# A change to a kernel

A Trainium2 kernel in raw Bass. Each change is traced through the code before it is run; then its result is given, and at the end why.

## The inputs

From the reference program:

~~~python
kernel_name = 'mk_adaln_attn_ffn_d1_seqx_r8_65ba74'
~~~

The reference program's inputs, by name, type and shape:

~~~text
x: float32 [4, 256, 256]
fside_BxSxS_0: float32 [4, 256, 256]
cond_512: float32 [4, 64]
L0_cond_w: float32 [256]
L0_cond_u: float32 [256]
L0_attn_Wq: float32 [256, 2048]
L0_attn_Wk: float32 [256, 512]
L0_attn_Wv: float32 [256, 512]
L0_attn_Wg: float32 [2048, 4]
L0_attn_Wd: float32 [512, 4]
L0_attn_Wo: float32 [2048, 256]
L0_cond2_w: float32 [256]
L0_cond2_u: float32 [256]
L0_ffn_gate_weight: float32 [64, 256]
L0_ffn_gate_up_weights: float32 [64, 256, 192]
L0_ffn_down_weights: float32 [64, 96, 256]
~~~

## The kernel

This version passes the check below. Parts that the changes do not touch are left out, as marked.

~~~python
from contextlib import ExitStack
import numpy as np
import concourse.bass as bass
from concourse import mybir
ALU = mybir.AluOpType
ACT = mybir.ActivationFunctionType
AX = mybir.AxisListType
F32 = mybir.dt.float32
F32R = mybir.dt.float32r
P = 128
KIB = 1024
BIG = float(2.0 ** 100)
FLT_MIN = float(np.finfo(np.float32).tiny)
FLT_BIG = 3.0e38
EXP_CAP = 30.0
SIG_CAP = 88.0
BANK = 512
def adaln_attn_ffn(nc, x, side, cond, w1, u1, Wq, Wk, Wv, Wg, Wd, Wo, w2, u2, gate_w, gate_up, down, out):
    NB, T, C = x.shape
    NT = NB * T
    CC = C // P
    TB = T // P
    NTB = NT // P
    KV = Wg.shape[1]
    HD = P
    H = Wq.shape[1] // HD
    G = H // KV
    NE, _, I2 = gate_up.shape
    I = I2 // 2
    TD = cond.shape[1]
    TOPK = 8
    SCALE = float(HD) ** -0.5
    NU = NB * KV
    EG = 4
    NG = NE // EG
    FK = EG * I // P
    HALF = NT // 2
    STEPS = 2 * FK
    assert C == 256 and T == 256 and G == 4 and EG * I == FK * P and HALF == BANK
    bias_d = nc.dram_tensor("bias_rows", [NB, KV, T], F32, kind="Internal").ap()
    empty_d = nc.dram_tensor("empty_rows", [NB, KV, T], F32, kind="Internal").ap()
    comb_d = nc.dram_tensor("combine_rows", [NE, NT], F32, kind="Internal").ap()
    with ExitStack() as ctx:
        slab_base = [0]
        slab = ctx.enter_context(nc.sbuf_tensor("slab", [P, 206 * KIB // 4], F32))
        base = nc.sbuf_base - 206 * KIB
        def at(name, shape, off, dt=F32):
            return nc.alloc_sbuf_tensor_at(name, shape, dt, offset=base + off)
        def sem(name):
            return ctx.enter_context(nc.semaphore(name))
        ps = ctx.enter_context(nc.psum_tensor("ps", [P, 8, BANK], F32))
        o = 0
        def take(n):
            nonlocal o
            r = o
            o += n
            return r
# ... lines 58 to 62 left out
        so = [small]
        def tiny(name, shape):
            n = int(np.prod(shape[1:])) * 4
            t = at(name, shape, so[0])
            so[0] += (n + 31) // 32 * 32
            assert so[0] <= small + 2 * KIB
            return t
# ... lines 70 to 77 left out
        rsum = tiny("rsum", [P, 2, 2 * G])
        rinv = tiny("rinv", [P, 2, 2 * G])
        wgd = tiny("wgd", [P, CC, 2 * KV])
        gd = tiny("gd", [P, TB, 2 * KV])
# ... lines 82 to 133 left out
        x_tm = at("x_tm", [P, NTB, C], r3 + 8 * KIB)
        lg0 = [at(f"lg0_{i}", [P, G, P], r3 + 6 * KIB * i) for i in range(2)]
        lg1 = [at(f"lg1_{i}", [P, G, T], r3 + 6 * KIB * i + 2 * KIB) for i in range(2)]
        oT = at("oT", [P, G, T], r3 + 12 * KIB)
        gw_rows = at("gw_rows", [NE, C], row_off)
# ... lines 139 to 176 left out
        rtop = at("rtop", [P, NTB, TOPK], take(256))
        rs8 = at("rs8", [P, NTB], take(32))
        ri8 = at("ri8", [P, NTB], take(32))
        osb = at("osb", [P, NTB, C], take(8 * KIB))
        assert o <= 206 * KIB, o / KIB
        ld_side, ld_x = [sem("ld_side0"), sem("ld_side1")], [sem("ld_x0"), sem("ld_x1")]
        ld_cond, ld_wu, ld_gw, ld_wg, ld_wq, ld_wkv, ld_wo = (
            sem(n) for n in ("ld_cond", "ld_wu", "ld_gw", "ld_wg", "ld_wq", "ld_wkv", "ld_wo"))
        ident_ready = sem("ident_ready")
        turned = sem("turned")
        turned_dve = sem("turned_dve")
        turned_act = sem("turned_act")
        tf_sum = sem("tf_sum")
        tf_ready = sem("tf_ready")
        dec_ready = sem("dec_ready")
        wkv_hi, wkv_lo = sem("wkv_hi"), sem("wkv_lo")
        wq_hi, wq_lo = sem("wq_hi"), sem("wq_lo")
        dve_seq = sem("dve_seq")
        act_seq = sem("act_seq")
        cond_in = sem("cond_in")
        cond_exp = sem("cond_exp")
        cond_uv = sem("cond_uv")
        cond_scan = sem("cond_scan")
        cond_sum = sem("cond_sum")
        h_full, h_hi, h_lo = sem("h_full"), sem("h_hi"), sem("h_lo")
        proj_done, proj_hi, proj_lo = sem("proj_done"), sem("proj_hi"), sem("proj_lo")
        gate_exp = sem("gate_exp")
        bias_ready = sem("bias_ready")
        empty_ready = sem("empty_ready")
        rows_stored = sem("rows_stored")
        bm_loaded = [sem("bm_loaded0"), sem("bm_loaded1")]
        em_loaded = [sem("em_loaded0"), sem("em_loaded1")]
        bm_ready = sem("bm_ready")
        scores, logits, exps, recips, norms = (sem(n) for n in ("scores", "logits", "exps", "recips", "norms"))
        pt_done, pt_hi, pt_lo = sem("pt_done"), sem("pt_hi"), sem("pt_lo")
        ot_done, ot_copied = sem("ot_done"), sem("ot_copied")
        out_done, x_added = sem("out_done"), sem("x_added")
        gu_loaded = [sem("gu_loaded0"), sem("gu_loaded1")]
        w_hi, w_lo = sem("w_hi"), sem("w_lo")
        sig2_ready, h2_full, h2_hi, h2_lo = sem("sig2_ready"), sem("h2_full"), sem("h2_hi"), sem("h2_lo")
        rt_logits, rt_shift, rt_exp, rt_comb, rt_turned, rt_copied, rt_stored = (
            sem(n) for n in ("rt_logits", "rt_shift", "rt_exp", "rt_comb", "rt_turned", "rt_copied", "rt_stored"))
        gw_hi, gw_lo = sem("gw_hi"), sem("gw_lo")
        wb_first = [[sem(f"wb_first{h}{j}") for j in range(FK)] for h in range(2)]
        wb_loaded = [sem(f"wb_loaded{j}") for j in range(FK)]
        u_ready = sem("u_ready")
        gu_done, silu_done, a_ready, a_hi, a_lo, dn_done = (
            sem(n) for n in ("gu_done", "silu_done", "a_ready", "a_hi", "a_lo", "dn_done"))
        y_ready, y_turned, y_copied, stored = (sem(n) for n in ("y_ready", "y_turned", "y_copied", "stored"))
        def round_projs(u):
            b, n = divmod(u, KV)
            r = [("Q", u + 2, i) for i in range(2)] if u + 2 < NU else []
            if b + 1 < NB and n == 0:
                r += [("G", b + 1, 0), ("K", b + 1, 0), ("K", b + 1, 1)]
            if b + 1 < NB and n == 1:
                r += [("B", b + 1, 0), ("V", b + 1, 0), ("V", b + 1, 1)]
            return r
        first_projs = [("G", 0, 0), ("K", 0, 0), ("K", 0, 1), ("V", 0, 0), ("V", 0, 1), ("B", 0, 0),
                       ("Q", 0, 0), ("Q", 0, 1), ("Q", 1, 0), ("Q", 1, 1)]
        order = {}
        for j in first_projs + [j for u in range(NU) for j in round_projs(u)]:
            order[j] = len(order)
        jobs = [(0, 0), (0, 1), (0, 2), (1, 0), (0, 3), (1, 1), (1, 2), (1, 3)]
        job_no = {j: i for i, j in enumerate(jobs)}
        PARTS = 5
        round_jobs = [(c, b, part) for c, b in jobs[2:] for part in range(PARTS)]
        def round_parts(u):
            return round_jobs[2 * u:2 * u + 1], round_jobs[2 * u + 1:2 * u + 2]
        startup = ([("side", 0, 0), ("side", 0, 1), ("x", 0, 0), ("x", 0, 1), ("side", 1, 0), ("side", 1, 1),
                    ("wu", 0, 0), ("x", 1, 0), ("x", 1, 1), ("gw", 0, 0)]
                   + [("wq", m, 0) for m in range(H // 2)] + [("wv", m, 0) for m in range(KV // 2)] + [("wgd", 0, 0)])
        by_dve = ("side", "wu")
        def emptied_before(k):
            d = sum(s[0] in by_dve for s in startup[:k])
            return d, k - d
        out_banks = (0, 2, 4, 5)
        block = ctx.enter_context(nc.Block())
        @block.sync
        def _(sp):
            tm = lambda a, q: a.rearrange("b (j p) c -> p (b j) c", p=P)[:, 4 * q:4 * q + 4, :]
            sp.dma_start(side_tm[:, 0:4, :], tm(side, 0)).then_inc(ld_side[0], 16)
            sp.dma_start(x_tm[:, 0:4, :], tm(x, 0)).then_inc(ld_x[0], 16)
            sp.dma_start(cond_b[:], cond.rearrange("(o b) d -> o (b d)", o=1).to_broadcast([P, NB * TD])).then_inc(ld_cond, 16)
            for i, v in enumerate((w1, u1, w2, u2)):
                sp.dma_start(wu_rows[2 * i:2 * i + 2, :], v.rearrange("(a p) -> a p", p=P)).then_inc(ld_wu, 16)
            sp.dma_start(side_tm[:, 4:8, :], tm(side, 1)).then_inc(ld_side[1], 16)
            sp.dma_start(x_tm[:, 4:8, :], tm(x, 1)).then_inc(ld_x[1], 16)
            sp.dma_start(wk_raw[:], Wk.rearrange("(a p) n -> p a n", p=P)).then_inc(ld_wkv, 16)
            sp.dma_start(wv_raw[:], Wv.rearrange("(a p) n -> p a n", p=P)).then_inc(ld_wkv, 16)
            sp.dma_start(wq_raw[:], Wq.rearrange("(a p) n -> p a n", p=P)).then_inc(ld_wq, 16)
            sp.dma_start(gw_rows[:], gate_w).then_inc(ld_gw, 16)
            sp.dma_start(wg_sb[:], Wg.rearrange("(p m) n -> p m n", p=P)).then_inc(ld_wg, 16)
            sp.dma_start(wd_sb[:], Wd.rearrange("(p m) n -> p m n", p=P)).then_inc(ld_wg, 16)
            sp.dma_start(wo_sb[:], Wo.rearrange("(m p) n -> p m n", p=P)).then_inc(ld_wo, 16)
            for b in range(NB):
                sp.wait_ge(proj_hi, order[("B", b, 0)] + 1)
                sp.dma_start(bias_d[b].rearrange("n (t p) -> (n t) p", p=P), brow[:]).then_inc(rows_stored, 16)
                sp.wait_ge(empty_ready, b + 1)
                sp.dma_start(empty_d[b].rearrange("n (t p) -> (n t) p", p=P), erow[:]).then_inc(rows_stored, 16)
                sp.wait_ge(rows_stored, 32 * (b + 1))
                if b >= 2:
                    sp.wait_ge(logits, 3 * KV * (b - 1))
                    sp.wait_ge(ot_done, 2 * KV * (b - 1))
                else:
                    sp.wait_ge(turned, len(startup))
                row = lambda d, n: d[b:b + 1, :, 0:n].to_broadcast([P, KV, n])
                sp.dma_start(bm1[b % 2][:], row(bias_d, T)).then_inc(bm_loaded[b % 2], 16)
                sp.dma_start(bm0[b % 2][:], row(bias_d, P)).then_inc(bm_loaded[b % 2], 16)
                if b < 2:
                    sp.wait_ge(wq_lo, KV)
                sp.dma_start(emp[b % 2][:].bitcast(F32), row(empty_d, P)).then_inc(em_loaded[b % 2], 16)
            def load_raw(g, par):
                sp.dma_start(gu_raw[par][:], gate_up[bass.ds(g * EG, EG)].rearrange("e (a p) n -> p e a n", p=P)).then_inc(gu_loaded[par], 16)
                sp.dma_start(dn_raw[par][:], down.rearrange("e i c -> (e i) c")[bass.ds(g * (EG * I), EG * I), :].rearrange("(f p) c -> p f c", p=P)).then_inc(gu_loaded[par], 16)
            def load_wb(g):
                for j in range(FK):
                    sp.wait_ge(a_ready, g * STEPS - STEPS + FK + j + 1)
                    load_rows(g, j, 0, NT, wb_loaded[j])
            def load_rows(g, j, t0, t1, done):
                e0, r0 = divmod(j * P, I)
                n0 = I - r0
                for e, p0, p1 in ((e0, 0, n0), (e0 + 1, n0, P)):
                    sp.dma_start(wb[j][p0:p1, t0:t1], comb_d[bass.ds(g * EG + e, 1), t0:t1].to_broadcast([p1 - p0, t1 - t0])).then_inc(done, 16)
            sp.wait_ge(proj_lo, len(order))
            load_raw(0, 0)
            load_raw(1, 1)
            for h in range(2):
                sp.wait_ge(rt_copied, h + 1)
                ts = slice(h * HALF, (h + 1) * HALF)
                sp.dma_start(comb_d[:, ts], combT[:, ts]).then_inc(rt_stored, 16)
                sp.wait_ge(rt_stored, 16 * (h + 1))
                for j in range(FK):
                    load_rows(0, j, h * HALF, (h + 1) * HALF, wb_first[h][j])
            with sp.Fori(1, NG // 2) as pp:
                sp.wait_ge(w_lo, pp * 6 - 3)
                load_raw(pp * 2, 0)
                load_wb(pp * 2 - 1)
                sp.wait_ge(w_lo, pp * 6)
                load_raw(pp * 2 + 1, 1)
                load_wb(pp * 2)
            load_wb(NG - 1)
            for i in range(4):
                sp.wait_ge(y_copied, i + 1)
                sp.dma_start(tm(out, 0)[:, 0:2, :] if i == 0 else out.rearrange("b (j p) c -> p (b j) c", p=P)[:, 2 * i:2 * i + 2, :],
                             osb[:, 2 * i:2 * i + 2, :]).then_inc(stored, 16)
            sp.wait_ge(stored, 64)
        @block.gpsimd
        def _(pool):
            nc.gpsimd.memset(ident[:], 0.0).then_inc(ident_ready, 1)
            pool.wait_ge(ident_ready, 1)
            nc.gpsimd.affine_select(out=ident[:], in_=ident[:], compare_op=ALU.not_equal, fill=1.0, base=0,
                                    pattern=[[-1, P]], channel_multiplier=1).then_inc(ident_ready, 1)
            def f32(a):
                return a.bitcast(F32)
            def cond_products(job):
                n = job_no[job]
                b = job[1]
                pool.wait_ge(cond_exp, n + 1)
                nc.gpsimd.tensor_tensor(eukv[:], euk[:], vT[:, :, b * T:(b + 1) * T], ALU.mult).then_inc(cond_uv, 1)
            def cond_sums(job):
                n = job_no[job]
                pool.wait_ge(cond_scan, n + 1)
                pool.wait_ge(cond_uv, n + 1)
                nc.gpsimd.tensor_tensor(nf[:], nf[:], eukv[:], ALU.add).then_inc(cond_sum, 1)
                nc.gpsimd.tensor_tensor(df[:], df[:], euk[:], ALU.add).then_inc(cond_sum, 1)
            def masks(b):
                pool.wait_ge(bm_loaded[b % 2], 32 * (b // 2 + 1))
                for m in (bm0[b % 2][:], bm1[b % 2][:, :, P:T]):
                    nc.gpsimd.affine_select(out=m, in_=m, compare_op=ALU.is_ge, fill=BIG, base=0,
                                            pattern=[[0, KV], [-1, P]], channel_multiplier=1).then_inc(bm_ready, 1)
            def normalise(u):
                pool.wait_ge(recips, u + 1)
                for lg, c in ((lg0, 0), (lg1, 1)):
                    t = lg[u % 2]
                    w = t.shape[2]
                    nc.gpsimd.tensor_tensor(t[:], t[:], rinv[:, u % 2, c * G:c * G + G].unsqueeze(2).to_broadcast([P, G, w]),
                                            ALU.mult).then_inc(norms, 1)
            def wq_low(n):
                pool.wait_ge(wq_hi, n + 1)
                w = slice(n * G * HD, (n + 1) * G * HD)
                nc.gpsimd.tensor_tensor(wql[:, :, w], wq_raw[:, :, w], f32(wqh[:, :, w]), ALU.subtract).then_inc(wq_lo, 1)
            cond_products((0, 0))
            pool.wait_ge(wkv_hi, 1)
            nc.gpsimd.tensor_tensor(wkl[:], wk_raw[:], f32(wkh[:]), ALU.subtract).then_inc(wkv_lo, 1)
            cond_sums((0, 0))
            pool.wait_ge(wkv_hi, 2)
            nc.gpsimd.tensor_tensor(wvl[:], wv_raw[:], f32(wvh[:]), ALU.subtract).then_inc(wkv_lo, 1)
            wq_low(0)
            wq_low(1)
            cond_products((0, 1))
            masks(0)
            cond_sums((0, 1))
            wq_low(2)
            wq_low(3)
            normalise(0)
            for u in range(NU):
                b, n = divmod(u, KV)
                if u + 1 < NU:
                    normalise(u + 1)
                for slot in round_parts(u):
                    for c, jb, part in slot:
                        if part == 0:
                            cond_products((c, jb))
                        if part == 2:
                            cond_sums((c, jb))
                if n == 1 and b + 1 < NB:
                    masks(b + 1)
            def split_lo(g, par):
                for j in range(CC):
                    pool.wait_ge(w_hi, g * 3 + (j + 1))
                    src = gu_raw[par][:, :, j, :].rearrange("p e (s i) -> p s e i", s=2)
                    hi = f32(guh[par][:, j]).rearrange("p s (e i) -> p s e i", e=EG)
                    lo = gul[par][:, j].rearrange("p s (e i) -> p s e i", e=EG)
                    for s in range(2):
                        ins = nc.gpsimd.tensor_tensor(lo[:, s], src[:, s], hi[:, s], ALU.subtract)
                    ins.then_inc(w_lo, 1)
                pool.wait_ge(w_hi, g * 3 + 3)
                nc.gpsimd.tensor_tensor(dnl[par][:], dn_raw[par][:], f32(dnh[par][:]), ALU.subtract).then_inc(w_lo, 1)
            split_lo(0, 0)
            split_lo(1, 1)
            with pool.Fori(1, NG // 2) as pp:
                split_lo(pp * 2, 0)
                split_lo(pp * 2 + 1, 1)
        @block.scalar
        def _(act):
            seq = [0]
            def link(ins):
                seq[0] += 1
                ins.then_inc(act_seq, 1)
                act.wait_ge(act_seq, seq[0])
            def bank_of(k):
                return ps[:, k % 8, :]
            copy = lambda o_, i_, s=1.0: nc.scalar.activation(o_, i_, ACT.Copy, scale=s)
            def empty_startup(k):
                what, a, c = startup[k]
                act.wait_ge(turned, k + 1)
                p = bank_of(k)
                if what == "x":
                    s_ = slice(a * BANK, (a + 1) * BANK)
                    act.wait_ge(turned, k + 1)
                    copy(xT[:, c, s_], p)
                    return nc.scalar.activation(sig[:, c, s_], p, ACT.Sigmoid)
                if what == "gw":
                    return copy(gwT[:], p[:, 0:CC * NE].rearrange("p (c e) -> p c e", c=CC))
                if what == "wq":
                    return copy(wT[:, 2 * a:2 * a + 2, :], p.rearrange("p (m c) -> p m c", m=2))
                if what == "wv":
                    return copy(wvT[:, 2 * a:2 * a + 2, :], p.rearrange("p (m c) -> p m c", m=2))
                return copy(wgd[:], p[:, 0:CC * 2 * KV].rearrange("p (c e) -> p c e", c=CC))
            def proj_hi_part(j):
                kind, i, h = j
                k = order[j]
                act.wait_ge(proj_done, k + 1)
                p = ps[:, k % 2, :]
                if kind == "Q":
                    if i == 0 and h == 0:
                        act.wait_ge(wkv_lo, 2)
                    copy(qh[:, 2 * h:2 * h + 2, :], p.rearrange("p (m t) -> p m t", m=2), -SCALE).then_inc(proj_hi, 1)
                elif kind == "K":
                    if i == 1 and h == 0:
                        act.wait_ge(turned, len(startup))
                    copy(kh[i % 2][:, 2 * h:2 * h + 2, :], p.rearrange("p (m t) -> p m t", m=2)).then_inc(proj_hi, 1)
                elif kind == "V":
                    copy(vh[i % 2][:, h, :], p).then_inc(proj_hi, 1)
                elif kind == "G":
                    copy(gd[:], p[:, 0:TB * 2 * KV].rearrange("p (t e) -> p t e", t=TB)).then_inc(proj_hi, 1)
                    act.wait_ge(proj_lo, k + 1)
                    nc.scalar.activation(gs[:], ge[:], ACT.Exp).then_inc(gate_exp, 1)
                else:
                    if i > 0:
                        act.wait_ge(rows_stored, 32 * i)
                    copy(brow[:], p[0:8, 0:P]).then_inc(proj_hi, 1)
            def cond_exps(job):
                act.wait_ge(cond_in, job_no[job] + 1)
                nc.scalar.activation(ek[:], ek[:], ACT.Exp)
                nc.scalar.activation(euk[:], euk[:], ACT.Exp).then_inc(cond_exp, 1)
            def h_hi_part(b):
                act.wait_ge(h_full, b + 1)
                copy(hh[:, b % 2], hf[:, b % 2]).then_inc(h_hi, 1)
            def softmax_exp(u):
                for i in range(3):
                    act.wait_ge(logits, 3 * u + i + 1)
                    heads = range(G) if i == 0 else range(2 * (i - 1), 2 * i)
                    for h in heads:
                        t = (lg0 if i == 0 else lg1)[u % 2][:, h, :]
                        c = h if i == 0 else G + h
                        ins = nc.scalar.activation(t, t, ACT.Exp, bias=mneg[:, u % 2, c:c + 1], scale=-1.0,
                                                   accum_out=rsum[:, u % 2, c:c + 1])
                    ins.then_inc(exps, 1)
            for k in (2, 3, 7, 8):
                empty_startup(k).then_inc(turned_act, 1)
            act.wait_ge(tf_sum, 1)
            nc.scalar.activation(tf[:], tfsum[:], ACT.Sigmoid).then_inc(tf_ready, 1)
            act.wait_ge(turned_dve, 5)
            wcols = wu[:].rearrange("p (i s c) -> p i s c", i=2, s=2)[:, :, 0, :]
            link(nc.scalar.activation(edec[:], wcols, ACT.Exp))
            nc.scalar.activation(edec[:], edec[:], ACT.Exp, scale=-1.0).then_inc(dec_ready, 1)
            cond_exps((0, 0))
            act.wait_ge(ld_wkv, 32)
            copy(wkh[:], wk_raw[:]).then_inc(wkv_hi, 1)
            copy(wvh[:], wv_raw[:]).then_inc(wkv_hi, 1)
            for k in range(9, len(startup) - 1):
                empty_startup(k).then_inc(turned_act, 1)
            for n in range(KV):
                w = slice(n * G * HD, (n + 1) * G * HD)
                copy(wqh[:, :, w], wq_raw[:, :, w]).then_inc(wq_hi, 1)
            h_hi_part(0)
            empty_startup(len(startup) - 1).then_inc(turned_act, 1)
            for j in first_projs[:8]:
                proj_hi_part(j)
            cond_exps((0, 1))
            softmax_exp(0)
            for j in first_projs[8:]:
                proj_hi_part(j)
            softmax_exp(1)
            h_hi_part(1)
            for u in range(NU):
                early, late = round_parts(u)
                for i in range(3):
                    act.wait_ge(pt_done, 3 * u + i + 1)
                    copy(pth[i][:], ps[:, 5 + i, :]).then_inc(pt_hi, 1)
                projs = round_projs(u)
                nq = 2 if u + 2 < NU else 0
                for c, jb, part in early:
                    if part == 0:
                        cond_exps((c, jb))
                    if part == 4 and c == 0:
                        h_hi_part(jb)
                for j in projs[:nq]:
                    proj_hi_part(j)
                for i in range(2):
                    act.wait_ge(ot_done, 2 * u + i + 1)
                    copy(oT[:, :, i * P:(i + 1) * P], ps[:, 5 + i, :].rearrange("p (g q) -> p g q", g=G)).then_inc(ot_copied, 1)
                for j in projs[nq:]:
                    proj_hi_part(j)
                if u + 2 < NU:
                    softmax_exp(u + 2)
                for c, jb, part in late:
                    if part == 0:
                        cond_exps((c, jb))
                    if part == 4 and c == 0:
                        h_hi_part(jb)
            def split_hi(g, par, j):
                if j == 0:
                    act.wait_ge(gu_loaded[par], (g // 2) * 32 + 32 if isinstance(g, int) else g * 16 + (32 - 16 * par))
                if j < CC:
                    src = gu_raw[par][:, :, j, :].rearrange("p e (s i) -> p s e i", s=2)
                    dst = guh[par][:, j].rearrange("p s (e i) -> p s e i", e=EG)
                    for s in range(2):
                        ins = copy(dst[:, s], src[:, s])
                    ins.then_inc(w_hi, 1)
                else:
                    copy(dnh[par][:], dn_raw[par][:]).then_inc(w_hi, 1)
            act.wait_ge(turned, len(startup))
            copy(gwh[:], gwT[:]).then_inc(gw_hi, 1)
            for j in range(3):
                split_hi(0, 0, j)
            act.wait_ge(x_added, NU)
            for h in range(2):
                s_ = slice(h * HALF, (h + 1) * HALF)
                nc.scalar.activation(sig2[:, :, s_], xT[:, :, s_], ACT.Sigmoid).then_inc(sig2_ready, 1)
            for h in range(2):
                s_ = slice(h * HALF, (h + 1) * HALF)
                act.wait_ge(h2_full, h + 1)
                copy(h2h[:, :, s_], h2f[:, :, s_]).then_inc(h2_hi, 1)
            HT = NTB // 2
            for h in range(2):
                act.wait_ge(rt_shift, h + 1)
                nc.scalar.activation(rex[:, h * HT:(h + 1) * HT], rl[:, h * HT:(h + 1) * HT], ACT.Exp).then_inc(rt_exp, 1)
            for h in range(2):
                act.wait_ge(rt_turned, h + 1)
                copy(combT[:, h * HALF:(h + 1) * HALF], ps[0:NE, 2 + h, :]).then_inc(rt_copied, 1)
            def ffn_pair(pp, first=False, last=False):
                for s in range(2 * STEPS):
                    q = pp * (2 * STEPS) + s
                    g = s // STEPS
                    act.wait_ge(gu_done, q + 1)
                    nc.scalar.activation(sact[s % 2][:], ps[:, 4 + s % 2, :], ACT.Silu).then_inc(silu_done, 1)
                    if 1 <= s % STEPS <= 3 and not (last and g == 1):
                        if s % STEPS == 1 and not (first and g == 0):
                            act.wait_ge(dn_done, pp * (2 * STEPS) + g * STEPS)
                        split_hi(pp * 2 + g + 1, (g + 1) % 2, s % STEPS - 1)
                    act.wait_ge(a_ready, q + 1)
                    if not (first and s < 2):
                        act.wait_ge(dn_done, q - 1)
                    copy(ah[s % 2][:], aact[s % 2][:]).then_inc(a_hi, 1)
            ffn_pair(0, first=True)
            with act.Fori(1, NG // 2 - 1) as pp:
                ffn_pair(pp)
            ffn_pair(NG // 2 - 1, last=True)
            for i in range(4):
                act.wait_ge(y_turned, i + 1)
                copy(osb[:, 2 * i:2 * i + 2, :], ps[:, out_banks[i], :].rearrange("p (t c) -> p t c", t=2)).then_inc(y_copied, 1)
        @block.vector
        def _(dve):
            seq = [0]
            def link(ins):
                seq[0] += 1
                ins.then_inc(dve_seq, 1)
                dve.wait_ge(dve_seq, seq[0])
            V = nc.vector
            f32 = lambda a: a.bitcast(F32)
            def empty_startup(k):
                what, a, c = startup[k]
                dve.wait_ge(turned, k + 1)
                if what == "side":
                    return V.tensor_copy(vT[:, c, a * BANK:(a + 1) * BANK], ps[:, k % 8, :])
                return V.tensor_copy(wu[:], ps[:, k % 8, 0:8])
            def cond_part(c, b, part):
                n = job_no[(c, b)]
                v = vT[:, :, b * T:(b + 1) * T]
                d = lambda cc: decay[:, c, cc, b:b + 1]
                if part == 0:
                    V.tensor_scalar(ek[:], v, EXP_CAP, None, ALU.min)
                    for cc in range(CC):
                        ucol = wu[:, 4 * c + 2 + cc:4 * c + 3 + cc]
                        ins = V.tensor_scalar(euk[:, cc, :], v[:, cc, :], ucol, EXP_CAP, ALU.add, ALU.min)
                    ins.then_inc(cond_in, 1)
                elif part == 1:
                    dve.wait_ge(cond_exp, n + 1)
                    link(V.tensor_tensor(ekv[:], ek[:], v, ALU.mult))
                    for cc in range(CC):
                        dd = d(cc).to_broadcast([P, T])
                        V.tensor_tensor_scan(out=nf[:, cc, :], data0=dd, data1=ekv[:, cc, :], initial=0.0, op0=ALU.mult, op1=ALU.add)
                        ins = V.tensor_tensor_scan(out=df[:, cc, :], data0=dd, data1=ek[:, cc, :], initial=0.0, op0=ALU.mult, op1=ALU.add)
                    link(ins)
                elif part == 2:
                    for cc in range(CC):
                        dd = d(cc).to_broadcast([P, T])
                        V.tensor_tensor_scan(out=rev(nb_[:, cc, 0:T]), data0=dd, data1=rev(ekv[:, cc, :]), initial=0.0, op0=ALU.mult, op1=ALU.add)
                        ins = V.tensor_tensor_scan(out=rev(db_[:, cc, 0:T]), data0=dd, data1=rev(ek[:, cc, :]), initial=0.0, op0=ALU.mult, op1=ALU.add)
                    link(ins)
                    for cc in range(CC):
                        V.scalar_tensor_tensor(out=nf[:, cc, :], in0=nb_[:, cc, 1:T + 1], scalar=d(cc), in1=nf[:, cc, :], op0=ALU.mult, op1=ALU.add)
                        ins = V.scalar_tensor_tensor(out=df[:, cc, :], in0=db_[:, cc, 1:T + 1], scalar=d(cc), in1=df[:, cc, :], op0=ALU.mult, op1=ALU.add)
                    ins.then_inc(cond_scan, 1)
                elif part == 3:
                    dve.wait_ge(cond_sum, 2 * (n + 1))
                    link(V.tensor_scalar(df[:], df[:], 1e-8, None, ALU.max))
                    link(V.reciprocal(df[:], df[:]))
                else:
                    if c == 0:
                        link(V.scalar_tensor_tensor(out=nf[:], in0=nf[:], scalar=ofac[:, b:b + 1], in1=df[:], op0=ALU.mult, op1=ALU.mult))
                        dve.wait_ge(turned_act, 4)
                        V.tensor_tensor(hf[:, b % 2], nf[:], sig[:, :, b * T:(b + 1) * T], ALU.mult).then_inc(h_full, 1)
                    else:
                        link(V.scalar_tensor_tensor(out=sig[:, :, b * T:(b + 1) * T], in0=nf[:], scalar=ofac[:, b:b + 1], in1=df[:], op0=ALU.mult, op1=ALU.mult))
            def rev(a):
                return a[:, ::-1]
            def h_lo_part(b):
                dve.wait_ge(h_hi, b + 1)
                V.tensor_tensor(hl[:, b % 2], hf[:, b % 2], f32(hh[:, b % 2]), ALU.subtract).then_inc(h_lo, 1)
            def proj_lo_part(j):
                kind, i, h = j
                k = order[j]
                dve.wait_ge(proj_hi, k + 1)
                p = ps[:, k % 2, :]
                if kind == "Q":
                    s_ = slice(2 * h, 2 * h + 2)
                    V.scalar_tensor_tensor(out=ql[:, s_, :], in0=p.rearrange("p (m t) -> p m t", m=2), scalar=-SCALE,
                                           in1=f32(qh[:, s_, :]), op0=ALU.mult, op1=ALU.subtract).then_inc(proj_lo, 1)
                elif kind == "K":
                    s_ = slice(2 * h, 2 * h + 2)
                    V.tensor_tensor(kl[i % 2][:, s_, :], p.rearrange("p (m t) -> p m t", m=2), f32(kh[i % 2][:, s_, :]),
                                    ALU.subtract).then_inc(proj_lo, 1)
                elif kind == "V":
                    V.tensor_tensor(vl[i % 2][:, h, :], p, f32(vh[i % 2][:, h, :]), ALU.subtract).then_inc(proj_lo, 1)
                elif kind == "G":
                    V.tensor_scalar(ge[:], gd[:, :, 0:KV], -1.0, SIG_CAP, ALU.mult, ALU.min).then_inc(proj_lo, 1)
                    dve.wait_ge(gate_exp, i + 1)
                    link(V.tensor_scalar(gs[:], gs[:], 1.0, None, ALU.add))
                    link(V.reciprocal(gs[:], gs[:]))
                    link(V.scalar_tensor_tensor(out=gs[:], in0=gs[:], scalar=FLT_MIN, in1=gs[:], op0=ALU.is_ge, op1=ALU.mult))
                    link(V.tensor_tensor(gb[:], gs[:], gd[:, :, KV:2 * KV], ALU.mult))
                    link(V.scalar_tensor_tensor(out=gs[:], in0=gb[:], scalar=FLT_MIN, in1=gb[:], op0=ALU.is_ge, op1=ALU.mult))
                    link(V.tensor_scalar(gb[:], gs[:], FLT_MIN, -BIG, ALU.is_ge, ALU.mult))
                    V.scalar_tensor_tensor(out=bneg[:].rearrange("p n t -> p t n"), in0=gb[:], scalar=BIG, in1=gs[:],
                                           op0=ALU.add, op1=ALU.subtract).then_inc(bias_ready, 1)
                else:
                    V.tensor_tensor_scan(out=bscan[:], data0=brow[:], data1=brow[:], initial=FLT_BIG, op0=ALU.min,
                                         op1=ALU.min).then_inc(proj_lo, 1)
                    dve.wait_ge(proj_lo, k + 1)
                    if i > 0:
                        dve.wait_ge(rows_stored, 32 * i)
                    V.tensor_scalar(erow[:], bscan[:], BIG / 2, 1.0 / T, ALU.is_ge, ALU.mult).then_inc(empty_ready, 1)
            def make_logits(u):
                b, n = divmod(u, KV)
                dve.wait_ge(bm_ready, 2 * (b + 1))
                if u < 2:
                    dve.wait_ge(turned, 9)
                for i in range(3):
                    dve.wait_ge(scores, 3 * u + i + 1)
                    heads = range(G) if i == 0 else range(2 * (i - 1), 2 * i)
                    for h in heads:
                        if i == 0:
                            s, t, m, c = ps[:, 2, h * P:(h + 1) * P], lg0[u % 2][:, h, :], bm0[b % 2][:, n, :], h
                        else:
                            s, t, m, c = ps[:, 2 + i, (h % 2) * T:(h % 2 + 1) * T], lg1[u % 2][:, h, :], bm1[b % 2][:, n, :], G + h
                        ins = V.tensor_tensor_reduce(t, s, m, 1.0, FLT_BIG, ALU.add, ALU.min, mneg[:, u % 2, c:c + 1])
                    ins.then_inc(logits, 1)
            def row_sums(u):
                dve.wait_ge(exps, 3 * u + 3)
                link(V.scalar_tensor_tensor(out=rsum[:, u % 2, 0:G], in0=mneg[:, u % 2, 0:G], scalar=float(T - P) / BIG,
                                            in1=rsum[:, u % 2, 0:G], op0=ALU.mult, op1=ALU.add))
                V.reciprocal(rinv[:, u % 2, :], rsum[:, u % 2, :]).then_inc(recips, 1)
            V.memset(nb_[:, :, T:T + 8], 0.0)
            link(V.memset(db_[:, :, T:T + 8], 0.0))
# ... lines 684 to 692 left out
            dve.wait_ge(dec_ready, 1)
            link(V.tensor_scalar(dfac[:], tf[:], 0.5, 0.5, ALU.mult, ALU.add))
            V.tensor_scalar(ofac[:], tf[:], 0.2, 0.8, ALU.mult, ALU.add)
            for c in range(2):
                for cc in range(CC):
                    ins = V.tensor_scalar(decay[:, c, cc, :], dfac[:], edec[:, c, cc:cc + 1], None, ALU.mult)
            link(ins)
            for part in range(1, PARTS):
# ... lines 701 to 713 left out
            h_lo_part(1)
            for u in range(NU):
                b, n = divmod(u, KV)
                early, late = round_parts(u)
                for i in range(3):
                    dve.wait_ge(pt_hi, 3 * u + i + 1)
                    V.tensor_tensor(ptl[i][:], ps[:, 5 + i, :], f32(pth[i][:]), ALU.subtract).then_inc(pt_lo, 1)
                if u + 1 < NU:
                    row_sums(u + 1)
                for part in early:
                    cond_part(*part)
                for j in round_projs(u):
                    proj_lo_part(j)
                if u + 2 < NU:
                    make_logits(u + 2)
                for part in late:
# ... lines 730 to 738 left out
            for hf_ in range(2):
                s_ = slice(hf_ * HALF, (hf_ + 1) * HALF)
                dve.wait_ge(sig2_ready, hf_ + 1)
                V.tensor_tensor(h2f[:, :, s_], sig2[:, :, s_], sig[:, :, s_], ALU.mult).then_inc(h2_full, 1)
            dve.wait_ge(gw_hi, 1)
            V.tensor_tensor(gwl[:], gwT[:], f32(gwh[:]), ALU.subtract).then_inc(gw_lo, 1)
# ... lines 745 to 748 left out
            HT = NTB // 2
            wide = lambda a: a.unsqueeze(2).to_broadcast([P, HT, NE])
            for h in range(2):
                hs = slice(h * HT, (h + 1) * HT)
# ... lines 753 to 756 left out
            for h in range(2):
# ... lines 758 to 767 left out
                link(V.reciprocal(ri8[:, hs], rs8[:, hs]))
                V.tensor_tensor(rcomb[:, hs], rsel[:, hs], wide(ri8[:, hs]), ALU.mult).then_inc(rt_comb, 1)
            def add_ffn(h):
                dve.wait_ge(dn_done, NG * STEPS - (FK if h == 0 else 0))
                for m in range(CC):
                    xs = xT[:, m, h * HALF:(h + 1) * HALF]
                    V.tensor_tensor(xs, ps[:, 2 * m + h, :], xs, ALU.add).then_inc(y_ready, 1)
            def ffn_pair(pp, first=False, last=False):
                for s in range(2 * STEPS):
# ... lines 777 to 784 left out
                    dve.wait_ge(gu_done, q + 1)
                    V.tensor_tensor(uact[s % 2][:], ps[:, 6 + s % 2, :], wb[j][:, half * HALF:(half + 1) * HALF], ALU.mult).then_inc(u_ready, 1)
                    dve.wait_ge(u_ready, q + 1)
                    dve.wait_ge(silu_done, q + 1)
                    V.tensor_tensor(aact[s % 2][:], sact[s % 2][:], uact[s % 2][:], ALU.mult).then_inc(a_ready, 1)
                    dve.wait_ge(a_hi, q + 1)
                    V.tensor_tensor(al[s % 2][:], aact[s % 2][:], f32(ah[s % 2][:]), ALU.subtract).then_inc(a_lo, 1)
# ... lines 792 to 797 left out
        def _(pe):
            def mm3(o_, a, b_, start, stop):
                nc.tensor.matmul(o_, a[0], b_[0], start=start, stop=False)
                nc.tensor.matmul(o_, a[0], b_[1], start=False, stop=False)
                return nc.tensor.matmul(o_, a[1], b_[0], start=False, stop=stop)
            T_ = lambda o_, i_, n=P: nc.tensor.transpose(o_, i_, ident[0:n, 0:n])
# ... lines 804 to 841 left out
            def proj(j):
# ... lines 843 to 867 left out
                else:
                    wh, wl = (wqh, wql) if kind == "Q" else (wkh, wkl)
                    pe.wait_ge(h_lo, b + 1)
                    if kind == "Q" and i < KV:
                        pe.wait_ge(wq_lo, i + 1)
                    if k < 3:
                        pe.wait_ge(wkv_lo, 1)
# ... lines 875 to 895 left out
            def turn_probs(u):
                for i in range(3):
                    pe.wait_ge(norms, 2 * u + (1 if i == 0 else 2))
                    if u:
                        pe.wait_ge(*((ot_copied, 2 * (u - 1) + i + 1) if i < 2 else (x_added, u)))
                    for h in range(G):
                        src = lg0[u % 2][:, h, :] if i == 0 else lg1[u % 2][:, h, (i - 1) * P:i * P]
                        ins = T_(ps[:, 5 + i, h * P:(h + 1) * P], src)
                    ins.then_inc(pt_done, 1)
            def weigh_values(u):
# ... lines 906 to 911 left out
                mm3(p, val(0), (pth[0][:], ptl[0][:]), True, False)
                e_ = emp[b % 2][:, n:n + 1, :].to_broadcast([P, G, P])
                p3 = p.rearrange("p (g q) -> p g q", g=G)
                nc.tensor.matmul(p3, val(1)[0], e_, start=False, stop=False)
# ... lines 916 to 919 left out
            def project_out(u):
                b, n = divmod(u, KV)
                pe.wait_ge(ot_copied, 2 * u + 2)
                if u == 0:
                    pe.wait_ge(ld_wo, 16)
                for m in range(CC):
                    for h in range(G):
                        ins = nc.tensor.matmul(ps[:, 7, m * T:(m + 1) * T], wo_sb[:, n * G + h, m * P:(m + 1) * P], oT[:, h, :],
                                               start=(h == 0), stop=(h == G - 1))
                ins.then_inc(out_done, 1)
# ... lines 930 to 934 left out
            make_scores(1)
            for u in range(NU):
                turn_probs(u)
                projs = round_projs(u)
                nq = 2 if u + 2 < NU else 0
                for j in projs[:nq]:
                    proj(j)
                weigh_values(u)
                for j in projs[nq:]:
                    proj(j)
                if u + 2 < NU:
                    make_scores(u + 2)
                project_out(u)
# ... lines 948 to 1004 left out
            def turn_out(i):
                for t in range(2):
                    for m in range(CC):
                        ins = T_(ps[:, out_banks[i], (t * CC + m) * P:(t * CC + m + 1) * P], xT[:, m, (2 * i + t) * P:(2 * i + t + 1) * P])
                ins.then_inc(y_turned, 1)
# ... lines 1010 to 1019 left out
_INS = ['x', 'fside_BxSxS_0', 'cond_512', 'L0_cond_w', 'L0_cond_u', 'L0_attn_Wq', 'L0_attn_Wk', 'L0_attn_Wv', 'L0_attn_Wg',
        'L0_attn_Wd', 'L0_attn_Wo', 'L0_cond2_w', 'L0_cond2_u', 'L0_ffn_gate_weight', 'L0_ffn_gate_up_weights',
        'L0_ffn_down_weights']
_OUTS = [((4, 256, 256), 'float32')]
def kernel(**inputs):
# ... lines 1025 to 1030 left out
    for name in _INS:
        a = _np.ascontiguousarray(inputs[name])
        arrays[f"in_{name}_dram"] = a
        args.append(nc.dram_tensor(f"in_{name}_dram", a.shape, _mybir.dt.from_np(a.dtype), kind="ExternalInput").ap())
    for i, (shape, dtype) in enumerate(_OUTS):
        dt = _mybir.dt.from_np(_np.dtype(dtype))
        args.append(nc.dram_tensor(f"out_{i}_dram", shape, dt, kind="ExternalOutput").ap())
# ... lines 1038 to 1041 left out
~~~

## The check

Each version is built for the chip and then run in the instruction-level simulator with its race detector on. The run must end, and the outputs must be finite and agree with the reference within bounds. A version can fail by a data race, a semaphore race, a deadlock, NaN or inf, wrong values, a read of memory that it has not written, or a refusal by the build. The simulator fills memory that was never written with NaN and refuses most reads of bytes that still belong to an earlier tile. The race detector takes semaphore waits and drains, with what follows from them, as order. Queue order serves between TensorE's matmuls and transposes, except in the row-tile case below; on another engine it does not order a compute instruction's write after an earlier compute instruction's read, whatever the distance. It also counts as data races, when nothing orders them, two engines on one PSUM bank and 32-partition quadrant, reads included; two matmuls from different row tiles of one tiling mode into one bank and quadrant; and two Pool instructions in which different Q7 cores both read or both write the same 16 partitions, the cores being counted from each operand's start partition. A wait on an engine's compute instruction covers its earlier compute instructions. Most reads of SBUF or PSUM bytes last written under another tensor's name are refused, padding included.

## Change 1, to the kernel above

~~~diff
--- before.py
+++ after.py
@@ -344,13 +344,6 @@
                 for m in (bm0[b % 2][:], bm1[b % 2][:, :, P:T]):
                     nc.gpsimd.affine_select(out=m, in_=m, compare_op=ALU.is_ge, fill=BIG, base=0,
                                             pattern=[[0, KV], [-1, P]], channel_multiplier=1).then_inc(bm_ready, 1)
-            def normalise(u):
-                pool.wait_ge(recips, u + 1)
-                for lg, c in ((lg0, 0), (lg1, 1)):
-                    t = lg[u % 2]
-                    w = t.shape[2]
-                    nc.gpsimd.tensor_tensor(t[:], t[:], rinv[:, u % 2, c * G:c * G + G].unsqueeze(2).to_broadcast([P, G, w]),
-                                            ALU.mult).then_inc(norms, 1)
             def wq_low(n):
                 pool.wait_ge(wq_hi, n + 1)
                 w = slice(n * G * HD, (n + 1) * G * HD)
@@ -368,11 +361,8 @@
             cond_sums((0, 1))
             wq_low(2)
             wq_low(3)
-            normalise(0)
             for u in range(NU):
                 b, n = divmod(u, KV)
-                if u + 1 < NU:
-                    normalise(u + 1)
                 for slot in round_parts(u):
                     for c, jb, part in slot:
                         if part == 0:
@@ -453,6 +443,13 @@
             def h_hi_part(b):
                 act.wait_ge(h_full, b + 1)
                 copy(hh[:, b % 2], hf[:, b % 2]).then_inc(h_hi, 1)
+            def normalise(u):
+                act.wait_ge(recips, u + 1)
+                for lg, c in ((lg0, 0), (lg1, G)):
+                    for h in range(G):
+                        t = lg[u % 2][:, h, :]
+                        ins = copy(t, t, rinv[:, u % 2, c + h:c + h + 1])
+                    ins.then_inc(norms, 1)
             def softmax_exp(u):
                 for i in range(3):
                     act.wait_ge(logits, 3 * u + i + 1)
@@ -488,8 +485,10 @@
             softmax_exp(0)
             for j in first_projs[8:]:
                 proj_hi_part(j)
+            normalise(0)
             softmax_exp(1)
             h_hi_part(1)
+            act.wait_ge(wq_lo, KV)
             for u in range(NU):
                 early, late = round_parts(u)
                 for i in range(3):
@@ -507,6 +506,8 @@
                 for i in range(2):
                     act.wait_ge(ot_done, 2 * u + i + 1)
                     copy(oT[:, :, i * P:(i + 1) * P], ps[:, 5 + i, :].rearrange("p (g q) -> p g q", g=G)).then_inc(ot_copied, 1)
+                if u + 1 < NU:
+                    normalise(u + 1)
                 for j in projs[nq:]:
                     proj_hi_part(j)
                 if u + 2 < NU:
~~~

### Trace

1. Hunks in order.
 - Pool: `normalise` is removed. It had one `recips` wait and two `tensor_tensor` multiplies on `lg0`/`lg1`, with two `norms` increments per u.
 - Pool: the calls `normalise(0)` and `normalise(u + 1)` are removed.
 - ACT: a new `normalise` has a `recips` wait, then 2×G in-place copies with `scale=rinv[:, u % 2, c + h:c + h + 1]`. `norms` is incremented after each group of G.
 - ACT prefix: `normalise(0)` is placed before `softmax_exp(1)`, and `act.wait_ge(wq_lo, KV)` before the loop.
 - ACT loop: `normalise(u + 1)` is placed after the two `oT` copies.

2. Sizes. `brow` is filled from `p[0:8, 0:P]`, and TB=2, so KV=4. NB=4 gives NU=16. G=4.

3. Operand legality and indices. `copy` is an `activation` with `ACT.Copy` and scale `s`, and here `s` is a [128,1] fp32 SBUF operand. The Trainium skill's ScalarE page gives ACTIVATE a scale that may be an immediate or a [128,1] per-partition pointer. The tile slice is [P,128] for `lg0` and [P,256] for `lg1`. The old code used columns `c * G:c * G + G` with c in 0, 1, that is 0..3 and 4..7. The new c is 0 or G, so `c + h` is also 0..3 and 4..7. The values are unchanged, and `lg0`, `lg1` and `rinv` keep their names.

4. `norms` counts. Two increments per u remain: 2u+1 after `lg0`, 2u+2 after `lg1`. PE waits `2 * u + (1 if i == 0 else 2)`. For u=0 that is 1, 2, 2; for u=7 it is 15, 16, 16; for u=15 it is 31, 32, 32. The increment is on the fourth copy of each group, and a wait on it covers the three before it. All increments come from one engine.

5. Does the in-place copy read exponentials that ACT may not yet have finished? `softmax_exp(u)` increments `exps` up to 3u+3. `row_sums(u)` waits for `3 * u + 3` and then its `reciprocal` increments `recips` to u+1. ACT waits for u+1. The exponentials, `accum_out` and `rinv` are therefore all complete; queue order is not needed.

6. Start-up deadlock. ACT runs `softmax_exp(0)`, the projections for Q(1), then blocks on recips>=1. Where `row_sums(0)` stands is left out (701-713). The printed loop starts at `row_sums(u + 1)`, so it has to stand before `h_lo_part(1)` at 714. The DVE waits that ACT could now withhold are exps>=4 and h_hi>=2. The latter belongs to `h_lo_part(1)`, after that point. Logits for unit 1 need `scores`, and the Q(1) copies are already issued on ACT. PE waits on `norms` only in `turn_probs`, after `make_scores(1)`. No cycle shows.

7. First loop trip, u=0. ACT waits pt_done 1..3. PE issues these after norms 1, 2, which `normalise(0)` has supplied. ACT copies `pth`, runs exps for job (0,2), takes Q(2), then waits ot_done 1, 2. DVE takes pt_hi 1..3, then `row_sums(1)` needs exps>=6, supplied by `softmax_exp(1)` in the prefix. recips reaches 2 without anything later on ACT. `normalise(1)` passes, and norms 3, 4 release `turn_probs(1)`.

8. Middle trip, u=7. `normalise(8)` needs recips>=9. DVE's `row_sums(8)` needs exps>=27, given by `softmax_exp(8)` in trip 6, and pt_hi 24, given earlier in trip 7. PE needs neither norms 17 nor 18 before ot_done 16. Last trips: u=14 calls `normalise(15)` with recips>=16; u=15 skips the call, as DVE skips `row_sums`. At u=14 and u=15 nq=0, consistently in ACT and PE. No blocked loop.

9. The G projection on ACT stands after `normalise(u + 1)` and waits for proj_lo. DVE's G part waits `gate_exp`, which ACT issues after its own proj_lo wait. DVE's `row_sums(u+1)` comes before `round_projs`, so `normalise` does not wait behind G.

10. Reuse of `lg[u%2]`. `make_logits(u + 2)` writes it in DVE trip u, after `pt_hi` 3u+3. That increment follows `pt_done` 3u+3, hence PE's transposes, hence norms 2u+2. ACT's new accesses and PE's reads are both ordered before the overwrite. `softmax_exp(u + 2)` then waits `logits`.

11. Reuse of `rinv` and `rsum`. `row_sums(u + 1)` overwrites the slot read by `normalise(u - 1)`, now on ACT in trip u-2. DVE has waited ACT's pt_hi 3u+3, which covers it. `rsum[u % 2]` is rewritten by `softmax_exp(u + 2)` after `logits` of that unit, which DVE issues after `row_sums(u)`. Ordered.

12. Lost order from Pool. Previously norms told PE, and through pt_done ACT and DVE, that Pool had completed `wq_low(3)`. Does anything written in the loop overlay `wq_raw`? The address map is left out. The new `act.wait_ge(wq_lo, KV)` restores this knowledge before the first `pth` and `oT` write, and DVE's `ptl` write inherits it through `pt_hi`. Pool reaches four increments: `wq_low(3)` needs wq_hi 4, and the jobs before it need `cond_exp` 2 and `cond_scan` 2; ACT's parts precede the wait, and DVE's scan needs only that exp. `masks(0)` needs SP loads gated by `turned` and by the B projection chain, all earlier. No block.

13. Other Pool accesses. `cond_sums` is signalled by `cond_sum`, which DVE waits in part 3 before later rewriting `euk`, `nf` or `df`. `eukv` rewriting by Pool follows `cond_exp` of the next job, after that part 3. `masks` is signalled by `bm_ready`; SP's reload for b=2 waits logits 12, so it follows the masks of b=0. `load_raw(0, 0)` waits all `proj_lo`: by DVE trip 13 the mask results and cond_sum for job (1,2) are known, and SP itself waited wq_lo. Late `cond_products((1, 3))` was already behind `normalise(13)` in Pool's old order, so norms never covered it there.

14. Pool without the `recips` wait. It can run farther ahead, but `masks(b+1)` waits its DMA and cond steps wait ACT or DVE. `split_lo(0, 0)` waits `w_hi`, given by ACT after the whole loop; ACT now carries the recips knowledge and all ot_done. Its writes to `gul` keep their order.

15. Weighing. No lost edge, count mismatch or cycle shows. The riskiest new access is ACT's in-place scaling of `lg0`/`lg1`, closed by `act.wait_ge(recips, u + 1)`; the moved order on Pool's `wq_raw` read is closed by `act.wait_ge(wq_lo, KV)`. What stays uncertain is the unseen overlay map and the place of `row_sums(0)`. The forecast is that the version meets the check.

Verdict before the run: it passes the check (chance of passing: 90 in 100).

### Result

The version passed the check. It also gave the right result on a Trainium2 chip.

## Why change 1 passed

A near version failed with a data race:

~~~text
RaceCondition: Single-core race (core 0)
WRITE(pth1_110) without proper synchronization with prior op READ(wq_raw_108) which is Pool instruction #20, but this WRITE is only synchronized with Pool instructions through #19.
Prior Instruction I-430 :  PL TensorTensor wait:S[wq_hi]>=3 out=[dt.float32r@wql_84_set+1024:[[4096, 128], [2048, 2], [1, 512]]] in=[dt.float32@wq_raw_108_set+1024:[[4096, 128], [2048, 2], [1, 512]], dt.float32@wqh_83_set+1024:[[4096, 128], [2048, 2], [1, 512]]] op=AluOpType.subtract  update:S[wq_lo]++1
[cut]
~~~

From that version to this one:

~~~diff
--- before.py
+++ after.py
@@ -489,4 +489,5 @@
             softmax_exp(1)
             h_hi_part(1)
+            act.wait_ge(wq_lo, KV)
             for u in range(NU):
                 early, late = round_parts(u)
~~~

The easiest place to break was the order that left with Pool's `normalise`. In the old kernel, Pool issued `normalise(0)` after `wq_low(2)` and `wq_low(3)`. Its `norms` increment therefore reached ACT through `turn_probs(0)` and `pt_done`, and told ACT that both had finished reading `wq_raw`.

With `normalise` on ACT, the `norms` increments of `normalise(0)` carry nothing of `wq_low(2)` and `wq_low(3)`. Before the loop, the PE projections wait only for `wq_lo` 1 and 2 (Q of units 0 and 1). `h_hi_part(1)` carries Pool progress as far as `cond_sums((0, 1))`, likely the message's #19. Q of unit 2 waits for `wq_lo` 3, but only after `turn_probs(0)`, while ACT writes `pth[1]` before taking that projection.

The near version's message names this pair: ACT's write of `pth1_110` against Pool #20 reading `wq_raw_108`. Its `wait:S[wq_hi]>=3` and offset 1024 = 2 × 512 identify `wq_low(2)`. The two tensors thus share bytes, although the address map is not printed.

The only differing line, `act.wait_ge(wq_lo, KV)`, waits for 4, so all four low-part reads are complete before any `pth` write. The deciding rule is the check's: only semaphore waits or drains, with what follows from them, order two engines. The in-place scaling itself is ordered by `act.wait_ge(recips, u + 1)`.

The trace in hindsight. Step 12 decided it: it asked whether loop writes overlay `wq_raw` and closed this with `act.wait_ge(wq_lo, KV)`; the near run confirms overlay and need. It named `wq_low(3)`; the message catches `wq_low(2)`, issued just before it.

One false number, step 6: "exps>=4". `row_sums(0)` waits for 3 and `row_sums(1)` for 6; no printed wait asks for 4. The first is met by `softmax_exp(0)`, before `normalise(0)`, so the conclusion stands.

Steps 6 and 12 rested on left-out lines: the place of `row_sums(0)` and the address map. The pass settles that the start-up does not block and that no checked race remains; the chip result was also right.

To carry over. When work moves off an engine, list the earlier instructions of that engine whose completion its semaphore also announced, and check that every write onto the buffers they read still follows a wait that covers them.
